# A change to a kernel

A Trainium2 kernel in Tile for eight cores. Each change is traced through the code before it is run; then its result is given, and at the end why.

## The inputs

From the reference program:

~~~python
kernel_name = 'mk_pixart_seq_d2_seqx_r4_369de7'
~~~

The reference program's inputs, by name, type and shape, before any split over the cores:

~~~text
x: bfloat16 [64, 128, 256]
ctx_1024: bfloat16 [64, 128, 256]
cond_1024: bfloat16 [64, 256]
L0_xcond_Wq: bfloat16 [256, 256]
L0_xcond_bq: bfloat16 [256]
L0_xcond_Wkv: bfloat16 [256, 512]
L0_xcond_bkv: bfloat16 [512]
L0_xcond_Wp: bfloat16 [256, 256]
L0_xcond_bp: bfloat16 [256]
L0_xcond_Wss_q: bfloat16 [256, 512]
L0_xcond_bss_q: bfloat16 [512]
L0_xcond_Wss_kv: bfloat16 [256, 512]
L0_xcond_bss_kv: bfloat16 [512]
L1_xcond_adaln_w: bfloat16 [256, 1536]
L1_xcond_adaln_b: bfloat16 [1536]
L1_xcond_qkv_w: bfloat16 [256, 768]
L1_xcond_qkv_b: bfloat16 [768]
L1_xcond_sa_proj_w: bfloat16 [256, 256]
L1_xcond_sa_proj_b: bfloat16 [256]
L1_xcond_q_w: bfloat16 [256, 256]
L1_xcond_q_b: bfloat16 [256]
L1_xcond_kv_w: bfloat16 [256, 512]
L1_xcond_kv_b: bfloat16 [512]
L1_xcond_ca_proj_w: bfloat16 [256, 256]
L1_xcond_ca_proj_b: bfloat16 [256]
L1_xcond_fc1_w: bfloat16 [256, 1024]
L1_xcond_fc1_b: bfloat16 [1024]
L1_xcond_fc2_w: bfloat16 [1024, 256]
L1_xcond_fc2_b: bfloat16 [256]
~~~

## The kernel

This version passes the check below. Parts that the changes do not touch are left out, as marked.

~~~python
import numpy as np
import concourse.bass as bass
import concourse.tile as tile
from concourse import mybir
from concourse.masks import make_identity
from concourse.libnrt import PhysicalAddress, logical_to_physical_core_id
from concourse.replica_groups import get_dma_mask_from_physical
BF = mybir.dt.bfloat16
F32 = mybir.dt.float32
ALU = mybir.AluOpType
AF = mybir.ActivationFunctionType
CORES = ("core_a", "core_b", "hbm")
NB = 8
D = 256
def input_shard_spec():
    return {
        "x": (CORES, None, None),
        "ctx_1024": (CORES, None, None),
        "cond_1024": (CORES, None),
    }
class _Op:
    __slots__ = ("name", "engs", "fn", "deps", "alloc", "psum", "prio", "not_before", "after", "end", "eng", "slot")
class _Sched:
    XLAT = {"PE": 200, "ACT": 130, "DVE": 130, "POOL": 130, "SP": 2100, "DMA": 0, "ALL": 0}
    def __init__(self, bufs):
        self.ops, self.bufs = [], bufs
    def op(self, name, engs, fn, deps=(), alloc=None, psum=(), prio=0, not_before=0, after=()):
        o = _Op()
        o.name, o.engs, o.fn, o.prio, o.not_before = name, engs, fn, prio, not_before
        o.alloc = [alloc] if isinstance(alloc, str) else list(alloc or ())
        o.psum = [p if isinstance(p, tuple) else (p, 0) for p in psum]
        o.deps = [d for d in list(deps) + [p for p, _ in o.psum] if d is not None]
        o.after = after
        o.end = o.slot = None
        self.ops.append(o)
        return o
    def run(self, emit=True):
        users = {}
        for o in self.ops:
            for p, i in o.psum:
                users.setdefault((id(p), i), []).append(o)
        free = dict(self.FREE)
        slots = {k: [[] for _ in range(n)] for k, n in self.bufs.items()}
        def room(o):
            took = {}
            for a in o.alloc:
                c = [(max([0] + [u.end for u in sl]), i) for i, sl in enumerate(slots[a])
                     if i not in took.get(a, {}) and all(u.end is not None for u in sl)]
                if not c:
                    return None
                t, i = min(c)
                took.setdefault(a, {})[i] = t
            return took
        todo = list(self.ops)
        order = []
        while todo:
            best = []
            branch = None
            for o in todo:
                if any(d.end is None for d in o.deps) or any(d.end is None for d in o.after):
                    continue
                base = o.not_before
                occ = room(o)
                if "ALL" in o.engs:
                    t = max(d.end for d in o.deps) + o.not_before
                    if branch is None or o.prio < branch[0].prio:
                        branch = (o, t, occ is not None)
# ... lines 68 to 71 left out
                for e, dur in o.engs.items():
                    t = base
                    for d in o.deps:
                        t = max(t, d.end + (self.XLAT[d.eng] if (d.eng != e or e != "PE") else 0))
                    t = max(t, free.get(e, 0))
                    best.append((t, dur, e, o))
            if branch and (not best or branch[1] <= min(c[0] for c in best)):
                o, t, clear = branch
                if clear:
                    for e in ("PE", "ACT", "DVE", "POOL"):
                        free[e] = max(free.get(e, 0), t) + o.engs["ALL"]
                    o.end, o.eng = t, "ALL"
                    todo.remove(o)
                    order.append(o)
                    continue
                best = [c for c in best if not set(c[3].alloc) & set(o.alloc)]
            by_eng = {}
            for t, dur, e, o in best:
                by_eng.setdefault(e, []).append((t, dur, o))
            pick = None
            for e, l in by_eng.items():
                t0 = min(x[0] for x in l)
                c = min((x for x in l if x[0] <= t0 + self.WINDOW), key=lambda x: (x[2].prio, x[0]))
                if pick is None or (c[0], c[2].prio) < (pick[0], pick[3].prio):
                    pick = (c[0], c[1], e, c[2])
            assert pick, [(o.name, [d.name for d in o.deps if d.end is None], o.alloc) for o in todo][:12]
            t, dur, e, o = pick
            if len(o.engs) > 1:
                _, t, dur, e = min((tt + dd + self.BIAS.get(ee, 0), tt, dd, ee) for tt, dd, ee, oo in best if oo is o)
            took = room(o)
            o.end, o.eng = t + dur, e
            free[e] = o.end
            for a, d in took.items():
                (o.slot,) = d
                slots[a][o.slot] = users.get((id(o), 0), [o])
            todo.remove(o)
            order.append(o)
        self.makespan = max(o.end for o in order)
        self.busy = {e: sum(o.engs[e] for o in order if o.eng == e) for e in ("PE", "ACT", "DVE", "POOL")}
        if emit:
            for o in order:
                self.slot = o.slot
                o.fn(o.eng)
        return order
    WINDOW = 0
    FREE = {"POOL": 3600, "ACT": 1400, "SP": 17000}
    BIAS = {"DVE": 600, "ACT": 300}
def kernel(tc, ins, outs):
    nc = tc.nc
    out = outs[0]
    x, ctx, cond = ins["x"], ins["ctx_1024"], ins["cond_1024"]
    cst = tc.sbuf_pool(name="cst", bufs=1)
    big = tc.sbuf_pool(name="big", bufs=1)
    wk = tc.sbuf_pool(name="wk", bufs=8)
    wf = tc.sbuf_pool(name="wf", bufs=4)
    hp = tc.sbuf_pool(name="hp", bufs=2)
    pp = tc.sbuf_pool(name="pp", bufs=4)
    st = tc.sbuf_pool(name="st", bufs=12)
    fb = tc.sbuf_pool(name="fb", bufs=1)
    ps_mm = tc.psum_pool(name="ps_mm", bufs=1)
    ps_s = tc.psum_pool(name="ps_s", bufs=1)
    with cst as cst, big as big, wk as wk, wf as wf, hp as hp, pp as pp, st as st, fb as fb, ps_mm as ps_mm, ps_s as ps_s:
        mask_np = np.zeros((128, 19), np.float32)
# ... lines 135 to 137 left out
        mask_np[:, 13:16] = np.array([0, 1, 0])
        mask_np[:, 16:19] = np.array([1, 0, 1])
        table = nc.inline_tensor(mask_np)
        SCH = _Sched({"mm": 4, "s": 2})
        op = SCH.op
        xt = big.tile([128, NB, D], BF, name="xt")
        ct = big.tile([128, NB, D], BF, name="ct")
        rowsA = cst.tile([24, 128], BF, name="rowsA")
        rowsB = cst.tile([32, 128], BF, name="rowsB")
        rowsC = cst.tile([6, 128], BF, name="rowsC")
        rowt_of = {"A": rowsA, "B": rowsB, "C": rowsC}
        ROW = {}
        nrow = {"A": 0, "B": 0, "C": 0}
        T = {}
        clock = {"sp": 50, "dma": 0}
        def arrive(key, nbytes, sw=False):
            if sw:
                T[key] = 0
                return
            clock["sp"] += 365
            clock["dma"] = max(clock["dma"], clock["sp"] + 650) + nbytes / 330
            T[key] = clock["dma"] + 900
        def load_rows(name, g, eng):
            t = rowt_of[g]
            ap = ins[name]
            ap = ap.rearrange("(c p) -> c p", p=128) if len(ap.shape) == 1 else ap.rearrange("b (c p) -> (b c) p", p=128)
            n = ap.shape[0]
            ROW[name] = (g, nrow[g], n)
            eng.dma_start(out=t[nrow[g]:nrow[g] + n, :], in_=ap)
            nrow[g] += n
            arrive("rows_" + name, n * 256, eng is nc.gpsimd)
        W = {}
        WA = cst.tile([128, 3, 2, 1024], BF, name="WA")
        WPLACE = {"L0_xcond_Wq": (0, 0), "L0_xcond_Wkv": (0, 256), "L0_xcond_Wp": (0, 768), "L1_xcond_qkv_w": (1, 0), "L1_xcond_sa_proj_w": (1, 768),
                  "L1_xcond_q_w": (2, 0), "L1_xcond_kv_w": (2, 256), "L1_xcond_ca_proj_w": (2, 768)}
        def load_w(name, eng):
            ap = ins[name]
            kc = ap.shape[0] // 128
            if name in WPLACE:
                st_, lo = WPLACE[name]
                t = WA[:, st_, :, lo:lo + ap.shape[1]]
            else:
                t = cst.tile([128, kc, ap.shape[1]], BF, name="w_" + name)[:]
            eng.dma_start(out=t, in_=ap.rearrange("(c p) n -> p c n", p=128))
            W[name] = t
            arrive(name, ap.shape[0] * ap.shape[1] * 2)
        BR = {}
        def load_brow(name, eng):
            ap = ins[name]
            t = cst.tile([1, ap.shape[0]], BF, name="br_" + name)
            eng.dma_start(out=t[:], in_=ap.rearrange("(o n) -> o n", o=1))
            BR[name] = t
            arrive("br_" + name, 512, eng is nc.gpsimd)
        def load_pair(key, t, src, p, eng):
            eng.dma_start(out=t[:, 2 * p:2 * p + 2, :], in_=src[2 * p:2 * p + 2].rearrange("b t d -> t b d"))
            arrive((key, p), 131072)
        ctT = big.tile([128, 2, NB * 128], BF, name="ctT")
        ident = cst.tile([128, 128], BF, name="ident")
        epsc = {}
        with tc.manual_schedule(engines={mybir.EngineType.SP, mybir.EngineType.Pool}):
# ... lines 198 to 223 left out
            for e in (1e-5, 1e-6):
                epsc[e] = cst.tile([128, 1], F32, name=f"eps{len(epsc)}")
                nc.gpsimd.memset(epsc[e][:], e)
            maskodd_t = cst.tile([128, 19], F32, name="maskodd")
# ... lines 228 to 230 left out
        mhalf = cst.tile([128, 2], F32, name="mhalf")
        nc.gpsimd.memset(mhalf[:], -0.5)
        CS = maskodd_t
        nc.scalar.preload_act_table_set("natural_log_exp_and_others")
        VX = []
        NVX = 8
        for i in range(NVX):
            v = big.tile([128, 16, 32], BF, name=f"vx{i}")
            nc.vector.memset(v[:, :, 16:32], 1.0)
            VX.append(v)
        ones8 = cst.tile([1, 8], BF, name="ones8")
        nc.vector.memset(ones8[:], 1.0)
        den = big.tile([128, 3, NB, 16], F32, name="den")
        x1 = big.tile([128, NB, D], BF, name="x1")
        x2 = big.tile([128, NB, D], BF, name="x2")
# ... lines 246 to 248 left out
        R = {}
        SXA = cst.tile([128, 3, 2, NB], F32, name="SXA")
        SKA = cst.tile([128, 3, 2, NB], F32, name="SKA")
        BQA = cst.tile([128, 3, 2, NB], F32, name="BQA")
        nc.vector.memset(SXA[:, 2], 1.0)
        nc.vector.memset(SKA[:, 2], 1.0)
        SPLACE = {"S_q": SXA[:, 0], "S_kv": SKA[:, 0], "S_sa": SXA[:, 1], "bq0": BQA[:, 0], "bq1": BQA[:, 1], "bq2": BQA[:, 2]}
        def bc(ap, n):
            return ap.unsqueeze(2).broadcast_to([ap.shape[0], ap.shape[1], n]) if len(ap.shape) == 2 else ap.unsqueeze(3).broadcast_to([*ap.shape, n])
        def v_or_a(e, out_ap, in_ap):
            (nc.scalar.copy if e == "ACT" else nc.vector.tensor_copy)(out_ap, in_ap)
        def f_warm(i):
            def f(e):
                if i == 0:
                    R["warm"] = ps_mm.tile([128, 128], F32, name="ps_warm", tag="mm%d" % SCH.slot)
                for _ in range(4):
                    nc.tensor.matmul(R["warm"][:], lhsT=ident[:], rhs=ident[:], start=True, stop=True)
            return f
# ... lines 267 to 269 left out
        def transpose_rows(g, nb):
            t = rowt_of[g]
            n = nrow[g]
            def pe(e):
                R["psr" + g] = ps_mm.tile([128, n], BF, name="ps_r", tag="mm%d" % SCH.slot)
                nc.tensor.transpose(R["psr" + g][:], t[:], ident[0:n, 0:n])
            def ev(e):
                R["cols" + g] = cst.tile([128, n], F32, name="cols" + g)
                nc.vector.tensor_copy(R["cols" + g][:], R["psr" + g][:])
            o = op("rowsT" + g, {"PE": 100}, pe, alloc="mm", prio=-100, not_before=nb)
            return op("rowsE" + g, {"DVE": 100}, ev, psum=[o], prio=-100)
        def BT(n):
            g, r, k = ROW[n]
            return R["cols" + g][:, r:r + k]
# ... lines 284 to 286 left out
        def f_silu1(e):
            R["condT"] = BT("cond_1024").rearrange("p (b c) -> p c b", c=2)
            R["th"] = cst.tile([128, 2, NB], F32, name="th")
            nc.scalar.activation(R["th"][:], R["condT"], AF.Exp, scale=-1.0)
        def f_silu2(e):
            th2 = cst.tile([128, 2, NB], F32, name="th2")
            nc.vector.tensor_scalar(th2[:], R["th"][:], 1.0, None, ALU.add)
            th3 = cst.tile([128, 2, NB], F32, name="th3")
            nc.vector.reciprocal(th3[:], th2[:])
            R["sT"] = cst.tile([128, 2, NB], BF, name="sT")
            nc.vector.tensor_tensor(R["sT"][:], th3[:], R["condT"], ALU.mult)
        o_s1 = op("silu1", {"ACT": 150}, f_silu1, [oA], prio=-100)
        o_sT = op("silu2", {"DVE": 550}, f_silu2, [o_s1], prio=-100)
        def modT(key, wname, col0, nch, bias, prio, plus1=None, bfs=None, deps=()):
            def pe(e):
                ps = R["ps" + key] = ps_mm.tile([128, nch, NB], F32, name="ps_mod", tag="mm%d" % SCH.slot)
                for m in range(nch):
                    for k in range(2):
                        nc.tensor.matmul(ps[:, m, :], lhsT=W[wname][:, k, col0 + m * 128:col0 + (m + 1) * 128], rhs=R["sT"][:, k, :],
                                         start=(k == 0), stop=(k == 1))
            def ev(e):
                t = R[key] = cst.tile([128, nch, NB], F32, name="mod_" + key)
                nc.vector.tensor_tensor(t[:], R["ps" + key][:], bc(bias(), NB), ALU.add)
            def ev2(e):
                if plus1:
                    o = R[plus1[0]] = SPLACE[plus1[0]] if plus1[0] in SPLACE else cst.tile([128, 2, NB], F32, name=plus1[0])[:]
                    nc.vector.tensor_scalar(o, R[key][:, plus1[1]:plus1[1] + 2, :], 1.0, None, ALU.add)
                    if plus1[0] == "S_sa":
                        nc.vector.tensor_copy(SKA[:, 1], o)
                if bfs:
                    o = R[bfs[0]] = cst.tile([128, 2, NB], BF, name=bfs[0])
                    nc.vector.tensor_copy(o[:], R[key][:, bfs[1]:bfs[1] + 2, :])
# ... lines 319 to 321 left out
        def vecT(key, wname, col0, sh, bias, dt, prio, deps, rows):
            def pe(e):
                ps = R["ps" + key] = ps_mm.tile([128, 2, NB], F32, name="ps_mod", tag="mm%d" % SCH.slot)
                for m in range(2):
                    for k in range(2):
                        nc.tensor.matmul(ps[:, m, :], lhsT=W[wname][:, k, col0 + m * 128:col0 + (m + 1) * 128], rhs=R[sh][:, k, :],
                                         start=(k == 0), stop=(k == 1))
            def ev(e):
                t = R[key] = SPLACE[key] if key in SPLACE else cst.tile([128, 2, NB], dt, name=key)[:]
                nc.vector.tensor_tensor(t, R["ps" + key][:], bc(bias(), NB), ALU.add)
            o = op("vec" + key, {"PE": 250}, pe, [rows, *deps], alloc="mm", prio=prio, not_before=T[wname])
            return op("vecE" + key, {"DVE": 100}, ev, psum=[o], prio=prio)
        dpool = nc.dram_tensor("row_scratch", [6, NB, D], BF)
        rowt = cst.tile([NB, 6, D], BF, name="rowt")
        sel = cst.tile([NB, NB, 128], BF, name="sel")
        nc.scalar.copy(sel[:], bc(ident[0:NB, 0:NB], 128))
        BCT = cst.tile([128, 6, NB * D], BF, name="BCT")
        def bias_row(key, idx, vkey, wname, brow, prio, deps, gate=None, nb=0):
            def pe(e):
                ps = R["psP" + key] = ps_mm.tile([NB, D], F32, name="ps_row", tag="mm%d" % SCH.slot)
                if vkey:
                    for k in range(2):
                        nc.tensor.matmul(ps[:], lhsT=R[vkey][:, k, :], rhs=W[wname][:, k, :], start=(k == 0), stop=False)
                nc.tensor.matmul(ps[:], lhsT=ones8[:], rhs=BR[brow][:], start=not vkey, stop=True)
            def ev(e):
                if gate is None:
                    nc.vector.tensor_copy(rowt[:, idx, :], R["psP" + key][:])
                else:
                    nc.vector.tensor_tensor(rowt[:, idx, :], R["psP" + key][:], rowt[:, gate, :], ALU.mult)
            o = op("P" + key, {"PE": 400}, pe, deps, alloc="mm", prio=prio, not_before=max(T[wname] if wname else 0, nb))
            return op("PE" + key, {"DVE": 335}, ev, psum=[o], prio=prio)
        def scatter(name, lo, n, prio, deps):
            def f(e):
                nc.sync.dma_start(out=dpool[lo:lo + n].rearrange("g b d -> b g d"), in_=rowt[:, lo:lo + n, :])
            return op("scat" + name, {"SP": 400}, f, deps, prio=prio)
        def spread(name, g, prio, deps, nb=0):
            def f(e):
                nc.sync.dma_start(out=BCT[:, g, :], in_=dpool[g].rearrange("b d -> (b d)").unsqueeze(0).broadcast_to([128, NB * D]))
            o = op("spr" + name, {"SP": 400}, f, deps, prio=prio, not_before=nb)
            return op("spw" + name, {"DMA": 1600}, lambda e: None, [o], prio=prio)
        BSS_KV, BSS_Q = "L0_xcond_bss_kv", "L0_xcond_bss_q"
# ... lines 363 to 367 left out
        AW = "L1_xcond_adaln_w"
        AB = "L1_xcond_adaln_b"
        PB = 250
        o_msa = modT("m_sa", AW, 0, 4, lambda: BT(AB)[:, 0:4], PB, ("S_sa", 2), ("shsa", 0), [oB])
        o_mff = modT("m_ff", AW, 768, 4, lambda: BT(AB)[:, 6:10], PB + 900, ("S_ff", 2), None, [oB])
        QW = "L1_xcond_qkv_w"
        o_bq1 = vecT("bq1", QW, 0, "shsa", lambda: BT("L1_xcond_qkv_b")[:, 0:2], F32, PB, [o_msa], oB)
        o_v1 = vecT("v1", QW, 512, "shsa", lambda: BT("L1_xcond_qkv_b")[:, 4:6], BF, PB, [o_msa], oB)
        def f_c2(e):
            bq2 = R["bq2"] = SPLACE["bq2"]
            nc.vector.tensor_copy(bq2, bc(BT("L1_xcond_q_b"), NB))
            v2 = R["v2"] = cst.tile([128, 2, NB], BF, name="v2")
            nc.vector.tensor_copy(v2[:], bc(BT("L1_xcond_kv_b")[:, 2:4], NB))
        o_c2 = op("c2", {"DVE": 150}, f_c2, [oB], prio=PB + 100)
        o_gate = {}
        for gi, (row, col) in enumerate(((5, 512), (0, 1280))):
            def f_gate(e, row=row, col=col):
                psb = R["psb", row] = ps_mm.tile([NB, D], F32, name="ps_row", tag="mm%d" % SCH.slot)
                for k in range(2):
                    nc.tensor.matmul(psb[:], lhsT=R["sT"][:, k, :], rhs=W[AW][:, k, col:col + 256], start=(k == 0), stop=False)
                nc.tensor.matmul(psb[:], lhsT=ones8[:], rhs=BR[AB][:, col:col + 256], start=False, stop=True)
            def f_gate2(e, row=row):
                nc.vector.tensor_copy(rowt[:, row, :], R["psb", row][:])
# ... lines 391 to 403 left out
        def bcast(s):
            return BCT[:, (2, 3, 4, 1)[s], :]
        def gate(s):
            return BCT[:, 5 if s == 1 else 0, :]
        def wsel(s):
            if s == 0:
                return ("L0_xcond_Wq", 0), ("L0_xcond_Wkv", 0), ("L0_xcond_Wkv", 256), "L0_xcond_Wp", "bq0"
            if s == 1:
                return (QW, 0), (QW, 256), (QW, 512), "L1_xcond_sa_proj_w", "bq1"
            return ("L1_xcond_q_w", 0), ("L1_xcond_kv_w", 0), ("L1_xcond_kv_w", 256), "L1_xcond_ca_proj_w", "bq2"
        def FILL(v, half):
            return 1 if half == 0 or v < 4 else 0
        def lnorm(t, key, srct, sl, n, s, name, dep, nb, pr, late=False):
            eps = 1e-5 if s == 0 else 1e-6
            def f1(e):
                t["s6" + key] = st.tile([128, n, 6], F32, name="s6")
                t["mv" + key] = st.tile([128, n, 2], F32, name="mv")
                for i in range(n):
                    nc.vector.bn_stats(t["s6" + key][:, i, :], srct[:, sl + i, :])
            def f2(e):
                for i in range(n):
                    nc.vector.bn_aggr(t["mv" + key][:, i, :], t["s6" + key][:, i, :])
            def f3(e):
                mv, rs = t["mv" + key], st.tile([128, n], F32, name="rs")
                t["rs" + key] = rs
                lv = st.tile([128, n], F32, name="lnv")
                if e == "ACT":
                    nc.scalar.activation(lv[:], mv[:, :, 1], AF.Ln, bias=epsc[eps][:])
                    nc.scalar.activation(rs[:], lv[:], AF.Exp, scale=-0.5)
                else:
                    nc.gpsimd.tensor_scalar(lv[:], mv[:, :, 1], eps, None, ALU.add)
                    nc.gpsimd.tensor_tensor(rs[:], lv[:], mhalf[:, 0:n], ALU.pow)
            def f5(i):
                def f(e):
                    if i == 0:
                        t["xn" + key] = (wk if n == 1 else wf).tile([128, n, D], BF, name="xn" if n == 1 else "xnf")
                    mv, rs, xn = t["mv" + key], t["rs" + key], t["xn" + key][:, i, :]
                    if e == "POOL":
                        nm = st.tile([128, 1], F32, name="nm")
                        nc.gpsimd.tensor_scalar(nm[:], mv[:, i, 0:1], rs[:, i:i + 1], -1.0, ALU.mult, ALU.mult)
                        nc.gpsimd.tensor_scalar(xn, srct[:, sl + i, :], rs[:, i:i + 1], nm[:], ALU.mult, ALU.add)
                    else:
                        nc.vector.tensor_scalar(xn, srct[:, sl + i, :], mv[:, i, 0:1], rs[:, i:i + 1], ALU.subtract, ALU.mult)
                return f
            o = op(f"st{key}{name}", {"DVE": 335 * n}, f1, [dep], prio=pr, not_before=nb)
            o = op(f"ag{key}{name}", {"DVE": 75 * n + 60}, f2, [o], prio=pr)
            o = op(f"rs{key}{name}", {"POOL": 600} if late else {"ACT": 330, "POOL": 600}, f3, [o], prio=pr)
            if not late:
                ACT_LN.append(o)
            res, prev = [], None
            for i in range(n):
                prev = op(f"n{i}{key}{name}", {"DVE": 256, "POOL": 800}, f5(i), [o, prev], prio=pr)
                res.append(prev)
            return res
        def unit_ops(s, b):
# ... lines 459 to 463 left out
            name = f"{v}"
            prev = U[s - 1, b]["y"] if s else None
            def transp(key, get, dep, pr, side=None):
                def pe(e):
                    t["pt" + key] = ps_mm.tile([128, 2, 128], BF, name="ps_t", tag="mm%d" % SCH.slot)
                    for c in range(2):
                        nc.tensor.transpose(t["pt" + key][:, c, :], get()[:, c * 128:(c + 1) * 128], ident[:])
                return op(f"tr{key}{name}", {"PE": 125}, pe, [dep, side], alloc="mm", prio=pr)
            def dtransp(key, get, dep, pr):
                def f(e):
                    t[key] = wk.tile([128, 2, 128], BF, name=key if key == "OT" else "d" + key)
                    nc.sync.dma_start_transpose(out=t[key][:], in_=get())
                o = op(f"dt{key}{name}", {"SP": 450}, f, [dep], prio=pr)
                return op(f"dw{key}{name}", {"DMA": 230}, lambda e: None, [o], prio=pr)
            def dmod(key, S, o_S, o_t, pr):
                def f(e):
                    m = wk.tile([128, 2, 128], BF, name=key)
                    for c in range(2):
                        (nc.gpsimd if e == "POOL" else nc.vector).tensor_scalar(m[:, c, :], t[key][:, c, :], R[S][:, c, b:b + 1], 0.0, ALU.mult, ALU.add)
                    t[key] = m
                return op(f"dm{key}{name}", {"DVE": 230, "POOL": 560}, f, [o_S, o_t], prio=pr)
            def evac_mod(key, S, o_S, o_t, pr):
                def f(e):
                    t[key] = wk.tile([128, 2, 128], BF, name=key)
                    if e == "ACT":
                        for c in range(2):
                            nc.scalar.activation(t[key][:, c, :], t["pt" + key][:, c, :], AF.Copy, scale=R[S][:, c, b:b + 1])
                    else:
                        nc.vector.tensor_tensor(t[key][:], t["pt" + key][:], R[S][:, :, b:b + 1].broadcast_to([128, 2, 128]), ALU.mult)
                return op(f"ev{key}{name}", {"DVE": 335, "ACT": 450}, f, [o_S], psum=[o_t], prio=pr)
            def evac_plain(key, o_t, pr):
                def f(e):
                    t[key] = wk.tile([128, 2, 128], BF, name=key)
                    v_or_a(e, t[key][:], t["pt" + key][:])
                return op(f"ev{key}{name}", {"ACT": 300, "DVE": 200}, f, psum=[o_t], prio=pr)
            nbx = T[("x", b // 2)] if s == 0 else 0
            if s == 0:
# ... lines 501 to 520 left out
            def projT(wname, col0, aT):
                w = W[wname]
                ps = ps_mm.tile([128, 2, 128], F32, name="ps_p", tag="mm%d" % SCH.slot)
                for c in range(2):
                    for k in range(2):
                        nc.tensor.matmul(ps[:, c], lhsT=w[:, k, col0 + c * 128:col0 + (c + 1) * 128], rhs=t[aT][:, k], start=(k == 0), stop=(k == 1))
                return ps
            def f_k(e):
                t["psK"] = projT(*wk_, kvk)
            def f_ke(e):
                t["KT"] = wk.tile([128, 2, 128], BF, name="KT")
                v_or_a(e, t["KT"][:], t["psK"][:])
            def f_ko(e):
                t["KO"] = wk.tile([128, 2, 128], BF, name="KO")
                (nc.gpsimd if e == "POOL" else nc.vector).tensor_scalar(t["KO"][:], t["KT"][:], maskodd, 0.0, ALU.mult, ALU.add)
            def f_q(e):
                t["psQ"] = projT(*wq, "xT")
            def f_qe(e):
                t["QT"] = wk.tile([128, 2, 128], BF, name="QT")
                if e == "ACT":
                    for c in range(2):
                        nc.scalar.activation(t["QT"][:, c, :], t["psQ"][:, c, :], AF.Identity, bias=R[bq][:, c, b:b + 1])
                else:
                    nc.vector.tensor_tensor(t["QT"][:], t["psQ"][:], R[bq][:, :, b:b + 1].broadcast_to([128, 2, 128]), ALU.add)
            def f_v(e):
                w, col = W[wv[0]], wv[1]
                ps = t["psV"] = ps_mm.tile([128, D], F32, name="ps_v", tag="mm%d" % SCH.slot)
                for k in range(2):
                    nc.tensor.matmul(ps[:], lhsT=t[kvk][:, k], rhs=w[:, k, col:col + 256], start=(k == 0), stop=(k == 1))
            def f_ve(e):
                V = t["V"] = VX[v % NVX]
                v_or_a(e, V[:, :, 0:16], t["psV"][:].rearrange("p (h e) -> p h e", e=16))
# ... lines 553 to 562 left out
            def f_s(half):
                def f(e):
                    if "P" not in t:
                        t["P"] = pp.tile([128, 4, 4, 128], BF, name="P")
                    sp = t["s", half] = ps_s.tile([128, 2, 4, 128], F32, name="s", tag="s%d" % SCH.slot)
                    for _ in range(FILL(v, half)):
                        nc.tensor.matmul(sp[:, 0].rearrange("p j t -> p (j t)"), lhsT=ident[:], rhs=WA[:, 0, 0, 0:512], start=True, stop=True)
                    for j in range(4):
                        c, par = j // 2, j % 2
                        n = 32 if par else 16
                        lhs = t["KO"] if par else t["KT"]
                        for r in (2 * half, 2 * half + 1):
                            nc.tensor.matmul(sp[:, r % 2, j, :], lhsT=lhs[32 * r:32 * r + n, c, :], rhs=t["QT"][32 * r:32 * r + n, c, :],
                                             start=True, stop=True, tile_position=(32 * r, 0))
                return f
            def f_e(half):
                def f(e):
                    nc.scalar.activation(t["P"][:, 2 * half:2 * half + 2].rearrange("p r j t -> p (r j t)"),
                                         t["s", half][:].rearrange("p r j t -> p (r j t)"), AF.Exp, scale=0.25)
                return f
            def f_pv(half):
                def f(e):
                    if half == 0:
                        t["o"] = ps_mm.tile([128, 16, 32], F32, name="o", tag="mm%d" % SCH.slot)
                    o = t["o"]
                    for r in (2 * half, 2 * half + 1):
                        for j in range(4):
                            h = (j // 2) * 8 + 2 * r + (j % 2)
                            nc.tensor.matmul(o[:, h, :], lhsT=t["P"][:, r, j, :], rhs=t["V"][:, h, :], start=True, stop=True)
                return f
            def f_rec(e):
                nc.vector.reciprocal(den[:, s, b, :], t["o"][:, :, 16])
            def f_nrm(e):
                t["O"] = wk.tile([128, D], BF, name="O")
                nc.vector.tensor_tensor(t["O"][:].rearrange("p (h e) -> p h e", e=16), t["o"][:, :, 0:16], bc(den[:, s, b, :], 16), ALU.mult)
            pb = base + 10
            o_s0 = op(f"S{name}.0", {"PE": 330 + 215 * FILL(v, 0)}, f_s(0), [o_ke, o_ko, o_qe], alloc="s", prio=pb)
            o_e0 = op(f"E{name}.0", {"ACT": 904}, f_e(0), psum=[o_s0], prio=pb)
            o_s1 = op(f"S{name}.1", {"PE": 330 + 215 * FILL(v, 1)}, f_s(1), [o_s0], alloc="s", prio=pb + 1)
            o_e1 = op(f"E{name}.1", {"ACT": 904}, f_e(1), [o_e0], psum=[o_s1], prio=pb + 1)
            o_pv0 = op(f"PV{name}.0", {"PE": 205}, f_pv(0), [o_e0, o_e1, o_ve], alloc="mm", prio=pb + 2)
            o_pv = op(f"PV{name}.1", {"PE": 205}, f_pv(1), [o_e1, o_pv0], prio=pb + 2)
            t["pv"] = o_pv
            ACT_LN.append(o_e1)
            o_r = t["rec"] = op(f"R{name}", {"DVE": 165}, f_rec, [o_pv], psum=[o_pv0], prio=pb + 2)
            o_n = op(f"N{name}", {"DVE": 335}, f_nrm, [o_r], psum=[o_pv0], prio=pb + 2)
            if v < 2 or v >= 22:
                o_t = transp("OT", lambda: t["O"], o_n, base + 35)
                o_ot = evac_plain("OT", o_t, base + 35)
            else:
                o_ot = dtransp("OT", lambda: t["O"][:], o_n, base + 35)
            def f_y(e):
                ps = t["psY"] = ps_mm.tile([128, D], F32, name="ps_y", tag="mm%d" % SCH.slot)
                for k in range(2):
                    nc.tensor.matmul(ps[:], lhsT=t["OT"][:, k], rhs=W[wp][:, k, :], start=(k == 0), stop=(k == 1 and s > 0))
                if s == 0:
                    nc.tensor.matmul(ps[:], lhsT=sel[:, b, :], rhs=rowt[:, 2, :], start=False, stop=True)
            o_y = op(f"Y{name}", {"PE": 230 if s else 340}, f_y, [o_ot, o_xb], alloc="mm", prio=base + 36, not_before=T[wp])
            if s == 1:
                def f_y1(e):
                    t["g"] = wk.tile([128, D], BF, name="tg")
                    nc.vector.tensor_tensor(t["g"][:], t["psY"][:], gate(1)[:, b * D:(b + 1) * D], ALU.mult)
                def f_y2(e):
                    (nc.gpsimd if e == "POOL" else nc.vector).tensor_tensor(dst[:, b, :], t["g"][:], t["xb"][:, 0], ALU.add)
                o_y = op(f"YG{name}", {"DVE": 335}, f_y1, [o_bcg], psum=[o_y], prio=base + 36)
                t["y"] = op(f"YA{name}", {"DVE": 200}, f_y2, [o_y], prio=base + 36)
            else:
                def f_ya(e):
                    nc.vector.tensor_tensor(dst[:, b, :], t["psY"][:], t["xb"][:, 0] if s else src[:, b, :], ALU.add)
                t["y"] = op(f"YA{name}", {"DVE": 335}, f_ya, psum=[o_y], prio=base + 36)
        def resid(name, t, src, s, b0, n, prev, nb, pr):
            def f(e):
                t["xb"] = (wk if n == 1 else wf).tile([128, n, D], BF, name="xb" if n == 1 else "xbf")
                nc.gpsimd.tensor_tensor(t["xb"][:].rearrange("p i d -> p (i d)"), src[:, b0:b0 + n, :].rearrange("p i d -> p (i d)"),
                                        bcast(s)[:, b0 * D:(b0 + n) * D], ALU.add)
            return op(f"XB{name}", {"POOL": 580 * n}, f, [*(prev if isinstance(prev, list) else [prev]), (None, o_bc1, o_bc2, o_bc3[1])[s]], prio=pr, not_before=nb)
        XTF = big.tile([128, NB, 2, 128], BF, name="XTF")
        XBF = big.tile([128, NB, D], BF, name="XBF")
        PRE = {}
        def ffn_pre(b):
            t = {}
            base, name = 50 * (19 + b), f"f.{b}"
            prev = U[2, b]["y"]
            (ox,) = lnorm(t, "x", x3, b, 1, 3, name, prev, 0, base, b > 3)
            def pe(e):
                t["pt"] = ps_mm.tile([128, 2, 128], BF, name="ps_t", tag="mm%d" % SCH.slot)
                for c in range(2):
                    nc.tensor.transpose(t["pt"][:, c, :], t["xnx"][:, 0, c * 128:(c + 1) * 128], ident[:])
            o_t = op(f"trx{name}", {"PE": 125}, pe, [ox, o_mff], alloc="mm", prio=base + 1)
            def f(e):
                for c in range(2):
                    S, sh = R["S_ff"][:, c, b:b + 1], R["m_ff"][:, c, b:b + 1]
                    if e == "ACT":
                        nc.scalar.activation(XTF[:, b, c, :], t["pt"][:, c, :], AF.Identity, bias=sh, scale=S)
                    else:
                        nc.vector.tensor_scalar(XTF[:, b, c, :], t["pt"][:, c, :], S, sh, ALU.mult, ALU.add)
            o_x = op(f"evx{name}", {"DVE": 510, "ACT": 470}, f, [o_mff], psum=[o_t], prio=base + 2)
            def f_xb(e):
                nc.gpsimd.tensor_tensor(XBF[:, b, :], x3[:, b, :], bcast(3)[:, b * D:(b + 1) * D], ALU.add)
            o_xb = op(f"XB{name}", {"POOL": 580}, f_xb, [prev, o_bc3[1]], prio=base + 8, after=[ox])
            PRE[b] = [o_x, o_xb]
        def ffn_ops(p):
# ... lines 665 to 669 left out
            for m in range(8):
                def f1(e, m=m):
                    if "hT" not in t:
                        t["hT"] = hp.tile([128, 8, 2, 128], BF, name="hT")
                    ps = t["h", m] = ps_mm.tile([128, 2, 128], F32, name="ps_h", tag="mm%d" % SCH.slot)
                    for k in range(2):
                        nc.tensor.matmul(ps[:], lhsT=W[F1][:, k, m * 128:(m + 1) * 128],
                                         rhs=XTF[:, b0:b0 + 2, k, :], start=(k == 0), stop=(k == 1))
                def f2(e, m=m):
                    nc.scalar.activation(t["hT"][:, m], t["h", m][:], AF.Gelu_apprx_tanh, bias=BT("L1_xcond_fc1_b")[:, m:m + 1])
# ... lines 680 to 683 left out
            for i in range(2):
                for k0 in range(0, 8, 2):
                    def f3(e, i=i, k0=k0):
                        if k0 == 0 and i == 0:
                            t["psF"] = ps_s.tile([128, 2, 2 * D], F32, name="ps_f", tag="s%d" % SCH.slot)
                        ps = t["psF"]
                        for k in (k0, k0 + 1):
                            nc.tensor.matmul(ps[:, i, 0:D], lhsT=t["hT"][:, k, i, :], rhs=W[F2][:, k, :], start=(k == 0), stop=(k == 7))
# ... lines 692 to 696 left out
                def f4(e, i=i):
                    t["g", i] = hp.tile([128, D], BF, name="tg1")
                    nc.vector.tensor_tensor(t["g", i][:], t["psF"][:, i, 0:D], gate(3)[:, (b0 + i) * D:(b0 + i + 1) * D], ALU.mult)
                def f5(e, i=i):
                    nc.vector.tensor_tensor(fin[:, b0 + i, :], t["g", i][:], XBF[:, b0 + i, :], ALU.add)
                fins.append((i, f4, f5, yo))
# ... lines 703 to 705 left out
        REC_LO, REC_HI = 1e-36, 1e25
        onesc = cst.tile([128, 1], BF, name="onesc")
        nc.vector.memset(onesc[:], 1.0)
        xs = big.tile([128, D], BF, name="xs")
        recv = big.tile([128, 7, NB, D], BF, name="recv")
        def slow_path(lo, hi):
            ds = bass.ds
            def pst(shape, dt=F32):
                R["fbn"] = 1 - R.get("fbn", 0)
                return ps_s.tile(shape, dt, name="ps_fb", tag="s%d" % R["fbn"])
            def ln(src, eps, name):
                s6 = fb.tile([128, 6], F32, name="f_s6")
                mv = fb.tile([128, 2], F32, name="f_mv")
                nc.vector.bn_stats(s6[:], src)
                nc.vector.bn_aggr(mv[:], s6[:])
                lv = fb.tile([128, 1], F32, name="f_lv")
                nc.scalar.activation(lv[:], mv[:, 1:2], AF.Ln, bias=eps)
                rs = fb.tile([128, 1], F32, name="f_rs")
                nc.scalar.activation(rs[:], lv[:], AF.Exp, scale=-0.5)
                xn = fb.tile([128, D], BF, name="f_n" + name)
                nc.vector.tensor_scalar(xn[:], src, mv[:, 0:1], rs[:], ALU.subtract, ALU.mult)
                return xn
            def tr(src, name, scale=None):
                ps = pst([128, 2, 128], BF)
                for c in range(2):
                    nc.tensor.transpose(ps[:, c, :], src[:, c * 128:(c + 1) * 128], ident[:])
                t = fb.tile([128, 2, 128], BF, name=name)
                if scale is None:
                    nc.vector.tensor_copy(t[:], ps[:])
                else:
                    for c in range(2):
                        nc.vector.tensor_scalar(t[:, c, :], ps[:, c, :], scale[:, c:c + 1], None, ALU.mult)
                return t
            with tc.For_i(lo, hi) as b:
                nc.vector.tensor_copy(xs[:], xt[:, ds(b, 1), :].rearrange("p b d -> p (b d)"))
                ctb = recv[:, 5, 0, :]
                nc.vector.tensor_copy(ctb[:], ct[:, ds(b, 1), :].rearrange("p b d -> p (b d)"))
                cn = ln(ctb[:], CS[:, 10:11], "c")
                with tc.For_i(0, 3) as sv:
                    vec = fb.tile([128, 3, 2], F32, name="f_vec")
                    for i, A in enumerate((SXA, SKA, BQA)):
                        nc.vector.tensor_copy(vec[:, i, :], A[:, ds(sv, 1), :, ds(b, 1)].rearrange("p s c b -> p (s c b)"))
                    cv = fb.tile([128, 6], F32, name="f_cv")
                    nc.vector.tensor_copy(cv[:, 0:3], CS[:, ds(sv * 3 + 1, 3)])
                    for i in range(3):
                        nc.vector.tensor_copy(cv[:, 3 + i:4 + i], CS[:, ds(sv + 10 + 3 * i, 1)])
                    xn = ln(xs[:], cv[:, 3:4], "x")
                    kv = recv[:, 5, 1, :]
                    nc.vector.tensor_scalar(kv[:], cn[:], cv[:, 0:1], None, ALU.mult)
                    nc.vector.scalar_tensor_tensor(kv[:], ctb[:], cv[:, 1:2], kv[:], ALU.mult, ALU.add)
# ... lines 756 to 760 left out
                    def proj(col, aT):
                        ps = pst([128, 2, 128])
                        for c in range(2):
                            for k in range(2):
                                nc.tensor.matmul(ps[:, c, :], lhsT=w[:, k, col + c * 128:col + (c + 1) * 128], rhs=aT[:, k, :], start=(k == 0), stop=(k == 1))
                        return ps
                    ps = proj(256, kvT)
                    KT = recv[:, 4].rearrange("p b d -> p (b d)")[:, 0:256].rearrange("p (c t) -> p c t", c=2)
                    nc.vector.tensor_copy(KT[:], ps[:])
                    KO = recv[:, 4].rearrange("p b d -> p (b d)")[:, 256:512].rearrange("p (c t) -> p c t", c=2)
                    nc.vector.tensor_scalar(KO[:], KT[:], maskodd, 0.0, ALU.mult, ALU.add)
                    ps = proj(0, xT)
                    QT = recv[:, 4].rearrange("p b d -> p (b d)")[:, 512:768].rearrange("p (c t) -> p c t", c=2)
# ... lines 774 to 778 left out
                    V = fb.tile([128, 16, 17], BF, name="f_V")
                    nc.vector.memset(V[:, :, 16:17], 1.0)
                    nc.vector.tensor_copy(V[:, :, 0:16], ps[:].rearrange("p (h e) -> p h e", e=16))
                    PT = recv[:, 1].rearrange("p b d -> p (b d)").rearrange("p (r j t) -> p r j t", r=4, j=4)
                    for r in range(4):
# ... lines 784 to 790 left out
                        mx = fb.tile([128, 4], F32, name="f_mx")
                        nc.vector.tensor_reduce(mx[:], sp[:], mybir.AxisListType.X, ALU.max)
                        nm = fb.tile([128, 4], F32, name="f_nm")
# ... lines 794 to 806 left out
                    rec = fb.tile([128, 16], F32, name="f_rec")
                    nc.vector.reciprocal(rec[:], o[:, :, 16])
                    O = recv[:, 5, 2, :]
                    nc.vector.tensor_tensor(O[:].rearrange("p (h e) -> p h e", e=16), o[:, :, 0:16], bc(rec[:], 16), ALU.mult)
                    OT = tr(O, "f_OT")
# ... lines 812 to 825 left out
                sc = fb.tile([128, 2, 2], F32, name="f_sc")
# ... lines 827 to 830 left out
        def guard_ops(half):
# ... lines 832 to 834 left out
            def f1(e):
                d = den[:, 2, 4 * half + 3, :]
                nc.vector.tensor_reduce(g["m"][:, 0, 1:2], d, mybir.AxisListType.X, ALU.max)
                nc.vector.tensor_reduce(g["m"][:, 1, 1:2], d, mybir.AxisListType.X, ALU.min)
            def f0(e):
                g["m"] = cst.tile([128, 2, 2], F32, name="gm%d" % half)
                m4 = cst.tile([128, 2, 2], F32, name="gn%d" % half)
                for j, o_ in enumerate((ALU.max, ALU.min)):
                    nc.vector.tensor_reduce(m4[:, j, 0:1], den[:, 0:2, 4 * half:4 * half + 4, :].rearrange("p s b h -> p s (b h)"), mybir.AxisListType.XY, o_)
                    nc.vector.tensor_reduce(m4[:, j, 1:2], den[:, 2, 4 * half:4 * half + 3, :].rearrange("p b h -> p (b h)"), mybir.AxisListType.X, o_)
                for j, o_ in enumerate((ALU.max, ALU.min)):
                    nc.vector.tensor_tensor(g["m"][:, j, 0:1], m4[:, j, 0:1], m4[:, j, 1:2], o_)
            def f2(e):
                g["f"] = cst.tile([128, 4], BF, name="gf%d" % half)
                nc.vector.tensor_scalar(g["f"][:, 0:2], g["m"][:, 0, :], REC_HI, None, ALU.is_gt)
                nc.vector.tensor_scalar(g["f"][:, 2:4], g["m"][:, 1, :], REC_LO, None, ALU.is_lt)
            def f3(e):
                g["ps"] = ps_mm.tile([1, 4], F32, name="ps_g", tag="mm%d" % SCH.slot)
                nc.tensor.matmul(g["ps"][:], lhsT=onesc[:], rhs=g["f"][:], start=True, stop=True)
            def f4(e):
                g["i"] = cst.tile([1, 1], mybir.dt.int32, name="gi%d" % half)
                with nc.allow_low_precision("a count of at most 512"):
                    nc.vector.tensor_reduce(g["i"][:], g["ps"][:], mybir.AxisListType.X, ALU.add)
            def f5(e):
                ET = mybir.EngineType
                bad = nc.values_load(g["i"][:], min_val=0, max_val=512)
                with tc.If(bad > 0, preferred_fallthrough_block=True):
                    slow_path(4 * half, 4 * half + 4)
# ... lines 863 to 868 left out
        def f_ctT(e):
            nc.sync.dma_start_transpose(out=ctT[:], in_=ctx.rearrange("b t d -> (b t) d"))
        o_ctT0 = op("ctT", {"SP": 600}, f_ctT, prio=290)
        o_ctT = op("ctTw", {"DMA": 2000}, lambda e: None, [o_ctT0], prio=290)
        U = {}
        ACT_LN = []
        GUARD = [None, None]
# ... lines 876 to 884 left out
        ET = mybir.EngineType
# ... lines 886 to 888 left out
        PIECES = [(0, 2), (2, 4), (4, 6), (6, 7), (7, 8)]
        ov = out.rearrange("(r b) t d -> t r b d", b=NB)
        with tc.collective(replica_groups=[list(range(8))], shared_outs=[recv[:]], sems=len(PIECES)) as cc:
            for arm in tc.SwitchCoreId([mybir.EngineType.Pool, mybir.EngineType.SP], n=128):
# ... lines 893 to 904 left out
                else:
                    cc.wait_entry_barrier(synchronizes=[recv[:]])
                    for p, (lo, hi) in enumerate(PIECES):
                        nc.sync.dma_start(out=ov[:, 0, lo:hi, :], in_=fin[:, lo:hi, :])
                        cc.wait_inc(cc.sems[p], incs, acquire=[recv[:, :, lo:hi, :]])
                        for b in range(lo, hi):
                            nc.sync.dma_start(out=ov[:, 1:8, b, :], in_=recv[:, :, b, :])
~~~

## The check

Each version is built for the chip and then run in the instruction-level simulator with its race detector on. The run must end, and the outputs must be finite and agree with the reference within bounds. A version can fail by a data race, a semaphore race, a deadlock, NaN or inf, wrong values, a read of memory that it has not written, or a refusal by the build. The simulator fills memory that was never written with NaN and refuses most reads of bytes that still belong to an earlier tile. Tile gives a tile its slot at its first write; tiles of one tag take their slots in the order in which the code first writes them, while other ready work may be reordered; a deadlock over slots is found when the kernel is built.

## Change 1, to the kernel above

~~~diff
--- before.py
+++ after.py
@@ -41,6 +41,12 @@
                 users.setdefault((id(p), i), []).append(o)
         free = dict(self.FREE)
         slots = {k: [[] for _ in range(n)] for k, n in self.bufs.items()}
+        cols = {}
+        def pe_time(o, t, dur):
+            fast = cols.get(int(t // 3413) - 1, 0) >= 3060
+            if o.name.startswith("PV"):
+                return dur if fast else dur * 1.35
+            return dur * (1.2 if fast else 1.9)
         def room(o):
             took = {}
             for a in o.alloc:
@@ -74,7 +80,7 @@
                     for d in o.deps:
                         t = max(t, d.end + (self.XLAT[d.eng] if (d.eng != e or e != "PE") else 0))
                     t = max(t, free.get(e, 0))
-                    best.append((t, dur, e, o))
+                    best.append((t, pe_time(o, t, dur) if e == "PE" else dur, e, o))
             if branch and (not best or branch[1] <= min(c[0] for c in best)):
                 o, t, clear = branch
                 if clear:
@@ -100,6 +106,9 @@
                 _, t, dur, e = min((tt + dd + self.BIAS.get(ee, 0), tt, dd, ee) for tt, dd, ee, oo in best if oo is o)
             took = room(o)
             o.end, o.eng = t + dur, e
+            if e == "PE":
+                n = 256 if o.name.startswith("PV") else 512 if o.engs[e] > 400 and o.name[0] in "Sw" else 192 if o.name[0] == "S" else o.engs[e] * 2.2
+                cols[int(o.end // 3413)] = cols.get(int(o.end // 3413), 0) + n
             free[e] = o.end
             for a, d in took.items():
                 (o.slot,) = d
@@ -596,9 +605,9 @@
                 t["O"] = wk.tile([128, D], BF, name="O")
                 nc.vector.tensor_tensor(t["O"][:].rearrange("p (h e) -> p h e", e=16), t["o"][:, :, 0:16], bc(den[:, s, b, :], 16), ALU.mult)
             pb = base + 10
-            o_s0 = op(f"S{name}.0", {"PE": 330 + 215 * FILL(v, 0)}, f_s(0), [o_ke, o_ko, o_qe], alloc="s", prio=pb)
+            o_s0 = op(f"S{name}.0", {"PE": 280 + 215 * FILL(v, 0)}, f_s(0), [o_ke, o_ko, o_qe], alloc="s", prio=pb)
             o_e0 = op(f"E{name}.0", {"ACT": 904}, f_e(0), psum=[o_s0], prio=pb)
-            o_s1 = op(f"S{name}.1", {"PE": 330 + 215 * FILL(v, 1)}, f_s(1), [o_s0], alloc="s", prio=pb + 1)
+            o_s1 = op(f"S{name}.1", {"PE": 280 + 215 * FILL(v, 1)}, f_s(1), [o_s0], alloc="s", prio=pb + 1)
             o_e1 = op(f"E{name}.1", {"ACT": 904}, f_e(1), [o_e0], psum=[o_s1], prio=pb + 1)
             o_pv0 = op(f"PV{name}.0", {"PE": 205}, f_pv(0), [o_e0, o_e1, o_ve], alloc="mm", prio=pb + 2)
             o_pv = op(f"PV{name}.1", {"PE": 205}, f_pv(1), [o_e1, o_pv0], prio=pb + 2)
~~~

### Trace

1. The hunks in order.
   - Hunk 1, in `_Sched.run`: adds a dict `cols` and a function `pe_time(o, t, dur)`. Plain Python numbers; no buffer.
   - Hunk 2: the candidate tuple for engine "PE" carries `pe_time(o, t, dur)` in place of `dur`.
   - Hunk 3: after an op is picked on PE, a column count is added to `cols[int(o.end // 3413)]`.
   - Hunk 4: the durations of `S{name}.0` and `S{name}.1` go from 330 to 280, plus 215 per fill.
   No tile, tag, semaphore, shape or index is written differently; what can change is the order in which ops are emitted, the engine chosen for two-engine ops, and slot numbers.

2. Does the new Python run? `pe_time` reads `cols`, a local of `run` defined before it. The name `cols` also occurs as the string "cols" + g in `R`, which is a different thing. `t` is a number: `base = o.not_before`, then maxima with `d.end` and `free`. `int(t // 3413) - 1` at t=0 is -1, and `cols.get(-1, 0)` gives 0. `o.name[0]` needs a nonempty name; the printed names are all nonempty, and for the warm ops the name is on left-out lines. `o.name[0] in "Sw"` is a one-character test. `o.engs[e]` exists because e came from `o.engs.items()`. This closes without an exception.

3. Hunk 2 against the uses of `dur`. In the pick, `c = min((x for x in l if ...), key=lambda x: (x[2].prio, x[0]))` reads t, prio. `pick = (c[0], c[1], e, c[2])` carries the scaled duration, and `o.end = t + dur` uses it. Trial numbers: S of v=0, half 0, FILL 1: 280+215=495, cold 495*1.9=940.5, warm 594. PV: 205 warm, 276.75 cold. Floats are harmless: `o.end // 3413` is cast by int, `free[e]` is only read inside a maximum. Could a float reach emission? `o.fn(o.eng)` receives only the engine name and `self.slot = o.slot` is an index from `enumerate`. Closed: durations stay within the model.

4. `if len(o.engs) > 1:` re-minimises over `best` tuples. A tie in the first three fields falls to `ee`, a string. No op is compared. PE ops printed have one engine, so scaling adds nothing there.

5. Does the list order remain a legal topological order? An op is a candidate only when `any(d.end is None for d in o.deps) or any(d.end is None for d in o.after)` is false. So in `order`, every op follows its deps, whatever durations apply. `o.psum` producers are added to `deps`. Thus `t["psK"]`, `R["ps"+key]`, `t["P"]` and the like are set by an earlier emitted function. For state not covered by a dep: `f_s` creates `t["P"]` under `if "P" not in t`, so either half may be first, and o_s1 depends on o_s0 anyway. `f_pv(0)` depends on o_e0, o_e1, o_ve; `f_pv(1)` on o_pv0. All closed by deps.

6. Slot reuse of PSUM "mm%d" and "s%d". `room(o)` admits slot i only if `all(u.end is not None for u in sl)`, where sl is all users of the previous holder, by `slots[a][o.slot] = users.get((id(o), 0), [o])`. Therefore a new tile of tag mm2 is emitted only after all listed readers of the old one were emitted. PV is the special case: users of o_pv0 are o_r and o_n, both of which follow o_pv through o_r's deps. So PV.1 is emitted before the slot frees. S: user is o_e0 or o_e1. This is independent of times, and Tile adds the waits. With ps_mm bufs=1 per tag, first writes happen in emission order, and every old accessor precedes: no slot cycle from these pools.

7. Can the `run` loop get stuck, giving `assert pick`? A deadlock of the list scheduler needs all four "mm" slots held by ops whose users wait on other "mm" allocations. Take the holders: K, Q, V, transposes, Y, mod: each is evacuated by an op with psum of that producer. Does an evacuation depend on another mm op? `evac_mod` depends on [o_S], which leads to modT, an mm op; so a transpose emitted before its S holds mm until the mod is computed. `transp` takes a `side` dep, partly left out, and the FFN transpose lists o_mff. `f_y1` depends on o_bcg, reached by gates using mm; `o_y` for s=1 may hold mm while o_bcg is unfinished. Similarly QT evacuation depends on `bq`. Four such simultaneously held slots would be needed. Would altered timing produce this? PB is 250 and unit priorities grow as base, with `not_before` on weights; longer PE times delay PE ops relative to DMA arrivals, which makes gates and mods rather more ready by comparison. The deps that would decide are partly on left-out lines; no printed line shows the cycle. Left open as a small risk.

8. Non-PSUM pools. `wk` bufs=8 tags xT, KT, KO, QT, O, OT, tg, xb, xn; `pp` bufs=4; `st` bufs=12. These are not in `self.bufs`, so `_Sched` does not limit them. A ninth "QT" emitted before the last reader of any of the eight earlier ones has been emitted would wait in program order: the build could find a slot deadlock. How far can units run ahead? Priority is 50-stepped (`base = 50 * (19 + b)` in ffn_pre), and picks go to earliest start within WINDOW 0, priority only among ties. Xn for s=0 can run ahead through POOL/DVE. Late evaluation on slower PE: DVE and POOL stay at old speed while PE durations other than those of S and PV rise by 1.2 to 1.9, so LN for later units could lead further. For s=0, eight batches exist, and bufs is 8: `xn` of eight units fit exactly. For s=1 each unit needs U[0,b]["y"], and its xn for s=1 follows the s=0 unit's own use. The ninth xn (s=1,b=0) needs Y of unit 0, which requires xn of unit 0 consumed. In what order could a later unit hold an older slot? Tag order is emission order: when this ninth xn is emitted, unit 0's xn has been consumed, so its slot is free. x pairs arrive in order, so unit 0 leads.

9. The same argument for `QT`, `KT`, `P`: eight units per stage, four for `pp`. P is created at S.0, whose "s" slots number 2; each waits for its exp. A fifth P requires an earlier P's PV emitted; PV needs o_e1, o_ve and an mm slot. Could five S.0 be emitted before the first PV? PV prio is pb+2, S of the next unit pb+50; ready PV competes on start time alone. Exp takes 904 per half on ACT, 1808 per unit, and PE busy per unit is far below that even at 1.9 (S about 2*940, warm about 2*594, plus PV 2*277). Cold: 1881+554+projections exceeds 1808, so PE may become the model's limiter, but then ready PV has the same start (`free[PE]`) as later S and wins by prio. A backlog of PV is thus not built.

10. VX: `V = t["V"] = VX[v % NVX]` is a named buffer; v+8 rewrites it. Tile tracks RAW/WAR only in emission order. If V of unit 8 were emitted before PV of unit 0, values would be wrong. For s>0, unit v needs the preceding stage's y for the same b, which follows PV of v-8 if v=8s+b: the kv path for s=1 comes from x1, and the s=2 kv from ctx, where lines 501 to 520 and 553 to 562 are left out; `t["pv"] = o_pv` exists to be a dep there. The change leaves that alone.

11. SP ops and DMA transposes: emission order on SP follows deps; Tile serializes transposing streams. The "ALL" guard branch: deps and `clear` still hold; alloc clearance unchanged.

12. Weighing: only emission order, the engine chosen for two-engine ops, and slot numbers move. The riskiest new thing is a reordered allocation holding "mm" slots or wk tags out of order; `room(o)` with its `u.end is not None` test and the deps close the PSUM side, and the pools have depth matching eight batches. Data order is carried by deps plus Tile's tracking. The forecast is a pass, the residual being a slot deadlock found at build.

Verdict before the run: it passes the check (chance of passing: 84 in 100).

### Result

The version deadlocked.

~~~text
concourse.bass_interp.DeadlockException: Deadlock detected!
Tile xn_577 (needed by I-578, InstTensorScalarPtr from kernel.py::455) is waiting for a slot of tag 'xn' (without tag= or offset=, a tile's tag is its name) of pool 'wk' (bufs=8); all of that tag's slots are held by xn_373, xn_397, xn_430, xn_461, xn_499, xn_521, xn_549, xn_561.
If the tiles on a line above must be live at the same time, raise bufs= for their tag or give some of them another tag.
Core 0, ins I-582, InstTensorCopy from kernel.py::387 deadlocked waiting for instruction I-578, InstTensorScalarPtr from kernel.py::455 to start in instruction I-582
Core 0, ins I-584, InstTensorCopy from kernel.py::389 deadlocked waiting for instruction I-582, InstTensorCopy from kernel.py::387 to start in instruction I-584
Core 0, ins I-590, InstBNStatsAggregate from kernel.py::434 deadlocked waiting for instruction I-584, InstTensorCopy from kernel.py::389 to start in instruction I-590
Core 0, ins I-594, InstBNStats from kernel.py::431 deadlocked waiting for instruction I-590, InstBNStatsAggregate from kernel.py::434 to start in instruction I-594
Core 0, ins I-601, InstTensorScalarPtr from kernel.py::443 deadlocked waiting for instruction I-590, InstBNStatsAggregate from kernel.py::434 to complete in instruction I-601
Core 0, ins I-602, InstTensorTensor from kernel.py::444 deadlocked waiting for instruction I-601, InstTensorScalarPtr from kernel.py::443 to complete in instruction I-602
Core 0, ins I-616, InstTensorScalarPtr from kernel.py::544 deadlocked waiting for instruction I-594, InstBNStats from kernel.py::431 to start in instruction I-616
Core 0, ins I-617, InstBNStatsAggregate from kernel.py::434 deadlocked waiting for instruction I-594, InstBNStats from kernel.py::431 to complete in instruction I-617
Core 0, ins I-617, InstBNStatsAggregate from kernel.py::434 deadlocked waiting for instruction I-590, InstBNStatsAggregate from kernel.py::434 to start in instruction I-617
[cut]
~~~

## Trying a fix

The DVE write of `xn_577` at line 455, the `else` branch of `f5`, wants a ninth `wk` slot of tag `xn`, while eight earlier tiles, `xn_373` to `xn_561`, hold all slots. The DVE copies of `f_c2`, lines 387 and 389, and later statistics queue behind it. The message is cut before any PE line. `_Sched` counts only `mm` and `s`, so nothing keeps the number of emitted but untransposed `xn` tiles at 8. Hunk 2's `pe_time` makes transposes up to 1.9 times longer, whereas DVE and POOL keep their durations, so normalisations are emitted ahead. Step 8 counted one `xn` per batch; likely the context's use the tag too. A repair can order each ninth write after an earlier reader. Counting the tag in `room` does so without SBUF space or undoing the timing model.

~~~diff
--- before.py
+++ after.py
@@ -148,5 +148,5 @@
         mask_np[:, 16:19] = np.array([1, 0, 1])
         table = nc.inline_tensor(mask_np)
-        SCH = _Sched({"mm": 4, "s": 2})
+        SCH = _Sched({"mm": 4, "s": 2, "xn": 8})
         op = SCH.op
         xt = big.tile([128, NB, D], BF, name="xt")
@@ -462,5 +462,5 @@
             res, prev = [], None
             for i in range(n):
-                prev = op(f"n{i}{key}{name}", {"DVE": 256, "POOL": 800}, f5(i), [o, prev], prio=pr)
+                prev = op(f"n{i}{key}{name}", {"DVE": 256, "POOL": 800}, f5(i), [o, prev], alloc="xn" if n == 1 else None, prio=pr)
                 res.append(prev)
             return res
@@ -478,10 +478,10 @@
                     for c in range(2):
                         nc.tensor.transpose(t["pt" + key][:, c, :], get()[:, c * 128:(c + 1) * 128], ident[:])
-                return op(f"tr{key}{name}", {"PE": 125}, pe, [dep, side], alloc="mm", prio=pr)
+                return op(f"tr{key}{name}", {"PE": 125}, pe, [side], alloc="mm", psum=[dep], prio=pr)
             def dtransp(key, get, dep, pr):
                 def f(e):
                     t[key] = wk.tile([128, 2, 128], BF, name=key if key == "OT" else "d" + key)
                     nc.sync.dma_start_transpose(out=t[key][:], in_=get())
-                o = op(f"dt{key}{name}", {"SP": 450}, f, [dep], prio=pr)
+                o = op(f"dt{key}{name}", {"SP": 450}, f, psum=[dep], prio=pr)
                 return op(f"dw{key}{name}", {"DMA": 230}, lambda e: None, [o], prio=pr)
             def dmod(key, S, o_S, o_t, pr):
@@ -658,5 +658,5 @@
                 for c in range(2):
                     nc.tensor.transpose(t["pt"][:, c, :], t["xnx"][:, 0, c * 128:(c + 1) * 128], ident[:])
-            o_t = op(f"trx{name}", {"PE": 125}, pe, [ox, o_mff], alloc="mm", prio=base + 1)
+            o_t = op(f"trx{name}", {"PE": 125}, pe, [o_mff], alloc="mm", psum=[ox], prio=base + 1)
             def f(e):
                 for c in range(2):
~~~

With the normalisation registered as holder and its transpose as user, `room` admits a ninth `xn` only after a reader of an earlier one is emitted. Space stays the same. The left-out calls likely pass the normalisation op as `dep`; if not, the bound is empty. A scheduler cycle through `side`, or another `wk` or `pp` tag overrunning under the new order, remains possible. A pass is more likely than not. Chance of passing: 69 in 100.

The patched version passed the check.

The pass agrees with the cause: with `xn` counted, the check no longer finds the deadlock. The patched version was not run on a chip. It gives up normalising further ahead than eight such tiles. The hunks were not tested singly, and that `dep` is the normalisation op is a guess at left-out calls. `pe_time` is defined by hunk 1; hunk 2 applies it. The other `wk` tags, such as `KT` and `QT`, and `P` in `pp` (`bufs=4`) have no slot count either.

## Why change 1 failed

A new writer of a full rotating tag waits for the last readers of a tile that holds a slot, and where its engine's order is fixed, as by `tc.manual_schedule`, later work of its engine queues behind it. If the writer is emitted after such readers in straight code, this wait is harmless. If it is emitted before them, the build can stop, and it does when every such reader in turn waits for work behind the writer. The message shows the full tag and the DVE queue behind `xn_577`; it is cut before it shows what holds the readers. For `xn` the order comes from the emission order of `run`: before the patch the normalisation op had no `alloc`, so only dependencies and modelled times bounded the tiles in use. Before the change, the times then modelled kept eight slots enough; no printed line makes every new writer depend on those readers.

On a chip. The build stops while the instructions are being ordered, so no program exists and nothing reaches a chip.

The trace in hindsight. Step 8 went wrong. It saw that `wk` tags are "not in `self.bufs`, so `_Sched` does not limit them" and that LN "could lead further", then closed with "`xn` of eight units fit exactly".

That count takes one `xn` per batch and stage, though the calls of `lnorm` in `unit_ops` are on left-out lines. `lnorm` takes a `key`, and `f5` stores `t["xn" + key]` under the shared tag "xn" for every key when `n == 1`; `ffn_pre` adds another with key "x". The step also assumed that the ninth `xn` is s=1, b=0, which the dependency on Y of unit 0 would hold back. It did not check what orders any other ninth writer after a reader that frees a slot. The line `op(f"n{i}{key}{name}", ..., [o, prev], prio=pr)` shows beforehand that neither `alloc` nor `psum` does.

Step 9 carried the same count over to `QT` and `KT` as "the same argument". It reasoned that ready PV wins by `prio`; that says nothing of `xn`, whose writers run on DVE or POOL. It also calls PE time per unit far below 1808 even at 1.9, and then finds 1881+554, which is more. Step 12's "the pools have depth matching eight batches" rests on the same unchecked count. Step 7 spent its suspicion on "mm" slots, which `room` guards and the message does not name.

To carry over. When a change alters the durations in a list scheduler that fixes emission order, list every rotating tag the scheduler does not count and check that a dependency or a slot count, not the old timing, keeps each new tile behind the readers of the slot it takes.
